# A change to a kernel

A Trainium2 kernel in raw Bass. Each change is traced through the code before it is run; then its result is given, and at the end why.

## The inputs

From the reference program:

~~~python
kernel_name = 'mk_hybrid_d2_jaxref_r4_c755e7'
~~~

The reference program's inputs, by name, type and shape:

~~~text
L0_attn_a_x: float32 [4, 1024, 256]
L0_attn_a_ln_g: float32 [256]
L0_attn_a_ln_b: float32 [256]
L0_attn_a_W_in: float32 [256, 1024]
L0_attn_a_conv_w: float32 [512, 1, 4]
L0_attn_a_conv_b: float32 [512]
L0_attn_a_W_xproj: float32 [512, 48]
L0_attn_a_W_dt: float32 [16, 512]
L0_attn_a_b_dt: float32 [512]
L0_attn_a_A_log: float32 [512, 16]
L0_attn_a_D: float32 [512]
L0_attn_a_W_out: float32 [512, 256]
L0_attn_b_w: float32 [256]
L0_attn_b_u: float32 [256]
L0_attn_b_rk: float32 [256]
L0_attn_b_rv: float32 [256]
L0_attn_b_rr: float32 [256]
L0_attn_b_crk: float32 [256]
L0_attn_b_crr: float32 [256]
L0_attn_b_Wk: float32 [256, 256]
L0_attn_b_Wv: float32 [256, 256]
L0_attn_b_Wr: float32 [256, 256]
L0_attn_b_Wck: float32 [1024, 256]
L0_attn_b_Wcv: float32 [256, 1024]
L0_attn_b_Wcr: float32 [256, 256]
L0_attn_b_ln1_g: float32 [256]
L0_attn_b_ln1_b: float32 [256]
L0_attn_b_ln2_g: float32 [256]
L0_attn_b_ln2_b: float32 [256]
L0_ffn_W_router: float32 [8, 256]
L0_ffn_b_router: float32 [8]
L0_ffn_experts_inter: float32 [8, 256, 1024]
L0_ffn_experts_out: float32 [8, 1024, 256]
L1_attn_a_A_log: float32 [256, 16]
L1_attn_a_D_param: float32 [256]
L1_attn_a_W_delta: float32 [256, 256]
L1_attn_a_b_delta: float32 [256]
L1_attn_a_W_B: float32 [256, 16]
L1_attn_a_W_C: float32 [256, 16]
L1_attn_a_W_router: float32 [256, 4]
L1_attn_a_Wg: float32 [4, 256, 512]
L1_attn_a_Wu: float32 [4, 256, 512]
L1_attn_a_Wd: float32 [4, 512, 256]
L1_attn_a_wn_exp: float32 [4, 512]
L1_attn_a_norm_w: float32 [256]
L1_attn_b_wq: float32 [256, 64]
L1_attn_b_bq: float32 [64]
L1_attn_b_wqc: float32 [64, 128]
L1_attn_b_bqc: float32 [128]
L1_attn_b_wqr: float32 [256, 128]
L1_attn_b_bqr: float32 [128]
L1_attn_b_wkv: float32 [256, 64]
L1_attn_b_bkv: float32 [64]
L1_attn_b_wkr: float32 [256, 128]
L1_attn_b_bkr: float32 [128]
L1_attn_b_wkc: float32 [64, 128]
L1_attn_b_bkc: float32 [128]
L1_attn_b_wv: float32 [64, 256]
L1_attn_b_bv: float32 [256]
L1_attn_b_wo: float32 [256, 256]
L1_attn_b_bo: float32 [256]
L1_ffn_Wr: float32 [256, 16]
L1_ffn_Wg: float32 [16, 256, 128]
L1_ffn_Wu: float32 [16, 256, 128]
L1_ffn_Wd: float32 [16, 128, 256]
L1_ffn_Sg: float32 [256, 256]
L1_ffn_Su: float32 [256, 256]
L1_ffn_Sd: float32 [256, 256]
~~~

## The kernel

This version passes the check below. Parts that the changes do not touch are left out, as marked.

~~~python
import itertools
from contextlib import ExitStack
import numpy as np
import concourse.bass as bass
from concourse import mybir
F32, BF16, I32 = mybir.dt.float32, mybir.dt.bfloat16, mybir.dt.int32
ACT, ALU, AX = mybir.ActivationFunctionType, mybir.AluOpType, mybir.AxisListType
P = 128
NB, L, D = 4, 1024, 256
T_ALL = NB * L
NT = T_ALL // P
DT = D // P
CH = 512
NC = T_ALL // CH
TPC = CH // P
CPB = L // CH
LN_EPS = 1e-5
BAR_B_MAX, H_MAX = 10.0, 10000.0
class Engine:
    def __init__(self, eng, name, stack, nc):
        self.e, self.n, self.seen = eng, 0, {}
        self.sem = stack.enter_context(nc.semaphore("done_" + name))
    def did(self, inst):
        self.n += 1
        inst.then_inc(self.sem, 1)
        return (self.sem, self.n)
    def wait(self, *marks):
        for m in marks:
            if m is None:
                continue
            if type(m) is list:
                self.wait(*m)
                continue
            sem, value = m
            if self.seen.get(sem.name, 0) < value:
                self.e.wait_ge(sem, value)
                self.seen[sem.name] = value
    def own(self):
        return (self.sem, self.n)
class Core:
    def __init__(self, nc, stack):
        self.nc, self.stack = nc, stack
        self.V = Engine(nc.vector, "vector", stack, nc)
        self.S = Engine(nc.scalar, "scalar", stack, nc)
        self.G = Engine(nc.gpsimd, "gpsimd", stack, nc)
        self.T = Engine(nc.tensor, "tensor", stack, nc)
        self.Q = Engine(nc.sync, "sync", stack, nc)
        self.streams, self.stage = {}, 0
        self.chunk_marks = [None] * NC
        self.owed, self.pending = False, None
    def dma(self, queue, out, in_, stream):
        return self.count(queue.e.dma_start(out, in_), stream)
    def count(self, inst, stream):
        if stream not in self.streams:
            self.streams[stream] = [self.stack.enter_context(self.nc.semaphore("dma_" + stream)), 0]
        s = self.streams[stream]
        s[1] += 16
        inst.then_inc(s[0], 16)
        return (s[0], s[1])
    def x_ready(self, c):
        if self.pending is not None:
            self.chunk_marks[c] = self.pending.through(TPC * (c + 1))
        return self.chunk_marks[c]
    def prefetch(self, n=1):
        if self.pending is not None:
            self.pending.prefetch(n)
    def x_is_ready(self):
        self.chunk_marks, self.pending = [self.V.own()] * NC, None
    def start_combine(self, M, ring=TPC):
        if self.owed:
            self.pending, self.owed = Combine(self, M, self.X, ring), False
    def barrier(self):
        marks = [e.own() for e in (self.V, self.S, self.G, self.T) if e.n]
        marks += [(s[0], s[1]) for s in self.streams.values()]
        for e in (self.V, self.S, self.G, self.T, self.Q):
            e.wait(*marks)
class Memory:
    def __init__(self, K):
        self.K, self.stack = K, ExitStack()
        K.stage += 1
        self.tag = f"s{K.stage}_"
    def sb(self, name, shape, dt=F32):
        return self.stack.enter_context(self.K.nc.sbuf_tensor(self.tag + name, shape, dt))
    def ps(self, name, shape, dt=F32):
        return self.stack.enter_context(self.K.nc.psum_tensor(self.tag + name, shape, dt))
    def free(self):
        self.K.barrier()
        self.stack.close()
def mid(ap, n):
    p, c = ap.shape
    return ap.unsqueeze(1).to_broadcast([p, n, c])
def last(ap, n):
    p, a = ap.shape
    return ap.unsqueeze(2).to_broadcast([p, a, n])
def layernorm_stats(K, M, src, n, wait, eps=LN_EPS):
    V, G = K.V, K.G
    st, mv, ve, rs = M.ln
    V.wait(wait)
    for i in range(n):
        V.did(V.e.bn_stats(st[:, i, :], src[:, i, :]))
    V.wait(V.own())
    for i in range(n):
        V.did(V.e.bn_aggr(mv[:, i, :], st[:, i, :]))
    V.wait(V.own())
    G.wait(V.did(V.e.tensor_scalar(ve[:, 0:n], mv[:, 0:n, 1], eps, None, ALU.add)))
    return G.did(G.e.tensor_tensor(rs[:, 0:n], ve[:, 0:n], K.neghalf[:, 0:n], ALU.pow))
def layernorm_apply(K, M, src, dst, n, stats):
    V = K.V
    st, mv, ve, rs = M.ln
    V.wait(stats)
    for i in range(n):
        V.did(V.e.tensor_scalar(dst[:, i, :], src[:, i, :], mv[:, i, 0:1], rs[:, i:i + 1],
                                ALU.subtract, ALU.mult))
    return V.own()
def layernorm_tiles(K, M, src, dst, n, wait):
    return layernorm_apply(K, M, src, dst, n, layernorm_stats(K, M, src, n, wait))
class Statistics:
    def __init__(self, M, i):
        self.ln = (M.sb(f"ln_stats{i}", [P, TPC, 6]), M.sb(f"ln_meanvar{i}", [P, TPC, 2]),
                   M.sb(f"ln_vareps{i}", [P, TPC]), M.sb(f"ln_rstd{i}", [P, TPC]))
def ln_buffers(M, n):
    M.ln = (M.sb("ln_stats", [P, n, 6]), M.sb("ln_meanvar", [P, n, 2]),
            M.sb("ln_vareps", [P, n]), M.sb("ln_rstd", [P, n]))
class Bank:
    def __init__(self, ap):
        self.ap, self.free = ap, None
def rotation(banks):
    turns = itertools.cycle(banks)
    return lambda: next(turns)
class Scan:
    AHEAD, RING = 2, 3
    def __init__(self, K, M, nd, ns):
        self.K, self.M, self.nd, self.ns = K, M, nd, ns
        self.dA = [M.sb(f"dA{i}", [P, nd, CH]) for i in range(self.RING)]
        self.dBu = [M.sb(f"dBu{i}", [P, nd, CH]) for i in range(self.RING)]
        self.Bb = [M.sb(f"Bb{i}", [P, CH]) for i in range(self.RING)]
        self.carry = M.sb("carry", [P, ns, nd])
        self.Bps = M.ps("B_rows", [P, CH])
        self.Cps = M.ps("C_rows", [P, CH])
        self.y = [M.ps(f"y_sum{i}", [P, CH]) for i in range(nd)]
        self.b_copied = self.y_free = None
        self.dbu_done, self.decayed, self.scanned, self.c_made, self.weighed, self.summed, self.b_marks = {}, {}, {}, {}, {}, {}, {}
    def rows_b(self, g, BC3, sel, ready):
        n, r, S, T = g % self.ns, g % self.RING, self.K.S, self.K.T
        T.wait(ready, self.b_copied)
        b_made = T.did(T.e.matmul(self.Bps[:], sel[:, n, :], BC3, start=True, stop=True))
        before = g - self.RING
        S.wait(b_made, self.dbu_done.get(before), self.scanned.get(before))
        self.b_copied = self.b_marks[g] = S.did(S.e.activation(self.Bb[r][:], self.Bps[:], ACT.Copy))
    def inputs(self, g, dt, dtu, A, ready):
        nd, n, r, S, G = self.nd, g % self.ns, g % self.RING, self.K.S, self.K.G
        before = g - self.RING
        S.wait(ready, self.scanned.get(before))
        for d in range(nd):
            S.did(S.e.activation(self.dA[r][:, d, :], dt[:, d, :], ACT.Exp, scale=A[:, d, n:n + 1]))
        self.decayed[g] = S.own()
        G.wait(ready, self.b_marks[g], self.summed.get(before))
        self.dbu_done[g] = G.did(G.e.tensor_tensor(self.dBu[r][:], dtu, mid(self.Bb[r][:], nd), ALU.mult))
    def rows_c(self, g, BC3, sel, ready):
        T, n = self.K.T, g % self.ns
        T.wait(ready, self.weighed.get(g - 1))
        self.c_made[g] = T.did(T.e.matmul(self.Cps[:], sel[:, 16 + n, :], BC3, start=True, stop=True))
    def scan(self, g, general=None):
        nd, V = self.nd, self.K.V
        c, n, r = g // self.ns, g % self.ns, g % self.RING
        V.wait(self.decayed[g], self.dbu_done[g])
        for d in range(nd):
            V.did(V.e.tensor_tensor_scan(
                self.dBu[r][:, d, :], self.dA[r][:, d, :], self.dBu[r][:, d, :],
                0.0 if c % CPB == 0 else self.carry[:, n, d:d + 1], ALU.mult, ALU.add))
        if general is not None:
            general(self, r, n, c)
        self.scanned[g] = V.own()
    def weigh(self, g):
        nd, V, n, r = self.nd, self.K.V, g % self.ns, g % self.RING
        V.wait(self.scanned[g])
        V.did(V.e.tensor_copy(self.carry[:, n, :], self.dBu[r][:, :, CH - 1]))
        V.wait(self.c_made[g], V.own())
        self.weighed[g] = V.did(V.e.tensor_tensor(
            self.dBu[r][:], self.dBu[r][:], mid(self.Cps[:], nd), ALU.mult))
    def total(self, g):
        T, n, r = self.K.T, g % self.ns, g % self.RING
        T.wait(self.weighed[g])
        if n == 0:
            T.wait(self.y_free)
        for d in range(self.nd):
            T.did(T.e.matmul(self.y[d][:], self.K.ident[:], self.dBu[r][:, d, :],
                             start=n == 0, stop=n == self.ns - 1))
        self.summed[g] = T.own()
def run_scan(sc, front, take_y, back, operands, general=None):
    n_side = sum(1 for _ in front(0))
    last_side = sc.ns - 1 - sc.AHEAD
    n_total = NC * sc.ns
    def rows_b(g):
        dt, dtu, BC3, A, sel, ready = operands(g // sc.ns)
        sc.rows_b(g, BC3, sel, ready)
    def rows_c(g):
        dt, dtu, BC3, A, sel, ready = operands(g // sc.ns)
        sc.rows_c(g, BC3, sel, ready)
    def inputs(g):
        dt, dtu, BC3, A, sel, ready = operands(g // sc.ns)
        sc.inputs(g, dt, dtu, A, ready)
# ... lines 203 to 205 left out
    rows_c(0)
    for c in range(NC):
        side = itertools.chain(back(c - 1) if c else (), front(c + 1) if c + 1 < NC else ())
        pairs = -(-(n_side + 6) // 2)
        for n in range(sc.ns):
# ... lines 211 to 234 left out
            if ahead:
                inputs(g + sc.AHEAD)
    take_y(NC - 1)
    for _ in back(NC - 1):
        pass
def split3(K, src, dst, rest, ready):
    V = K.V
    V.wait(ready)
    V.wait(V.did(V.e.tensor_copy(dst[0:96, :], src[0:96, :])))
    V.did(V.e.tensor_tensor(rest[32:64, :], src[32:64, :], dst[32:64, :], ALU.subtract))
    V.wait(V.did(V.e.tensor_tensor(rest[64:96, :], src[64:96, :], dst[64:96, :], ALU.subtract)))
    V.did(V.e.tensor_copy(dst[32:64, :], rest[32:64, :]))
    V.wait(V.did(V.e.tensor_copy(dst[64:96, :], rest[64:96, :])))
    V.wait(V.did(V.e.tensor_tensor(rest[64:96, :], rest[64:96, :], dst[64:96, :], ALU.subtract)))
    return V.did(V.e.tensor_copy(dst[64:96, :], rest[64:96, :]))
def mamba_stage(K, W):
    V, S, G, T, Q = K.V, K.S, K.G, K.T, K.Q
    X = K.X
    DI, NS, R = 512, 16, 16
    ND = DI // P
    M = Memory(K)
# ... lines 256 to 263 left out
    A = M.sb("A", [P, ND, NS])
# ... lines 265 to 300 left out
    def front(c):
# ... lines 302 to 310 left out
        K.x_written[c] = added = V.did(V.e.tensor_tensor(x4, x4, xn[:], ALU.add))
        yield
        yield
        h_ready = layernorm_apply(K, M, xn, xn, TPC, [stats, added])
        yield
        for k in range(DT):
            f = pick()
            T.wait(h_ready, f.free)
            for i in range(TPC):
                T.did(T.e.transpose(f.ap[:, i * P:(i + 1) * P], xn[:, i, k * P:(k + 1) * P], K.ident[:]))
            made = T.own()
            yield
            S.wait(made, st["hT_free"])
            f.free = hT_ready = S.did(S.e.activation(hT[:, k, :], f.ap[:], ACT.Identity,
                                                     bias=lnv[:, k, 1:2], scale=lnv[:, k, 0:1]))
            yield
        V.wait(st["hist"])
        if c % CPB:
            hist = V.did(V.e.tensor_copy(uraw[:, :, 0:3], uraw[:, :, CH:CH + 3]))
        else:
            hist = V.did(V.e.memset(uraw[:, :, 0:3], 0.0))
        for step in range(2 * ND):
            d, is_z = step // 2, step % 2
            e = d + ND * is_z
            f = pick()
            T.wait(hT_ready, f.free)
            for k in range(DT):
                T.did(T.e.matmul(f.ap[:], w_in[:, k, e * P:(e + 1) * P], hT[:, k, :],
                                 start=k == 0, stop=k == DT - 1))
            made = T.own()
            yield
            S.wait(made, hist, st["chunk_done"][r])
            f.free = S.did(S.e.activation(zs[r][:, d, :] if is_z else uraw[:, d, 3:3 + CH], f.ap[:], ACT.Copy))
            if not is_z:
                S.wait(f.free, st["u_free"])
                tapped = S.did(S.e.activation(cv[:, d, :], uraw[:, d, 0:CH], ACT.Identity,
                                              bias=vec[:, d, 4:5], scale=vec[:, d, 0:1]))
                yield
                continue
            V.wait(tapped)
            for t in range(1, 4):
                V.wait(V.did(V.e.scalar_tensor_tensor(cv[:, d, :], uraw[:, d, t:t + CH], vec[:, d, t:t + 1],
                                                      cv[:, d, :], ALU.mult, ALU.add)))
            yield
        st["hT_free"] = T.own()
        st["hist"] = V.own()
        S.wait(st["hist"], S.own())
        S.did(S.e.activation(u[r][:], cv[:], ACT.Silu))
        S.did(S.e.activation(zs[r][:], zs[r][:], ACT.Silu))
        st["u_free"] = S.own()
        yield
        yield
        f = pick()
        T.wait(st["u_free"], f.free)
        for k in range(ND):
            T.did(T.e.matmul(f.ap[0:96, :], w_bc[:, k, :, :].rearrange("p a b -> p (a b)"), u[r][:, k, :],
                             start=k == 0, stop=k == ND - 1))
        made = T.own()
        yield
        split_done = f.free = split3(K, f.ap, BC3[r], rest, [made, st["chunk_done"][r]])
        yield
        f = pick()
        T.wait(f.free)
        for k in range(ND):
            T.did(T.e.matmul(f.ap[0:R, :], w_dtr[:, k, :], u[r][:, k, :], start=k == 0, stop=k == ND - 1))
        made = T.own()
        yield
        S.wait(made)
        f.free = rank_ready = S.did(S.e.activation(dtr[:], f.ap[0:R, :], ACT.Copy))
        yield
        ab = cv
        for d in range(ND):
            f = pick()
            T.wait(f.free, rank_ready)
            T.did(T.e.matmul(f.ap[:], w_dt[:, d * P:(d + 1) * P], dtr[:], start=True, stop=True))
            made = T.own()
            yield
            S.wait(made, st["u_free"])
            absolute = S.did(S.e.activation(ab[:, d, :], f.ap[:], ACT.Abs, bias=vec[:, d, 5:6]))
            V.wait(absolute)
            relu = V.did(V.e.tensor_scalar(dt[r][:, d, :], f.ap[:], vec[:, d, 5:6], 0.0, ALU.add, ALU.max))
            f.free = [absolute, relu]
            yield
        S.wait(S.own())
        S.wait(S.did(S.e.activation(ab[:], ab[:], ACT.Exp, scale=-1.0)))
        S.did(S.e.activation(ab[:], ab[:], ACT.Ln, bias=1.0))
        yield
        yield
        V.wait(S.own(), V.own())
        made = V.did(V.e.tensor_tensor(dt[r][:], dt[r][:], ab[:], ALU.add))
        st["u_free"] = made
        G.wait(made)
        st["ready"][r] = [G.did(G.e.tensor_tensor(dtu[r][:], dt[r][:], u[r][:], ALU.mult)), made, split_done]
        yield
    def take_y(c):
        r = c % 2
        V.wait(sc.summed[(c + 1) * NS - 1])
        for d in range(ND):
            V.did(V.e.scalar_tensor_tensor(u[r][:, d, :], u[r][:, d, :], vec[:, d, 6:7], sc.y[d][:],
                                           ALU.mult, ALU.add))
        sc.y_free = V.own()
    def back(c):
# ... lines 413 to 430 left out
        st["chunk_done"][r] = [T.own(), V.own()]
    K.x_written = [None] * NC
    run_scan(sc, front, take_y, back, lambda c: (dt[c % 2], dtu[c % 2][:], BC3[c % 2][:], A, sel, st["ready"][c % 2]))
    K.x_is_ready()
    M.free()
SLOT_TILES = 80
SLOTS = SLOT_TILES * P
ZERO_ROW = SLOTS
DROPPED = 1 << 20
def channel_major(K, xn, xT, bank, ready, free):
    S, T = K.S, K.T
    marks = []
    for k in range(DT):
        f = bank()
        T.wait(ready, f.free)
        for i in range(TPC):
            T.did(T.e.transpose(f.ap[:, i * P:(i + 1) * P], xn[:, i, k * P:(k + 1) * P], K.ident[:]))
        S.wait(T.own(), free)
        f.free = S.did(S.e.activation(xT[:, k, :], f.ap[:], ACT.Copy))
        marks.append(f.free)
    return marks
class Routing:
    def __init__(self, K, M, E, capacity=None):
        self.K, self.M, self.E, self.cap = K, M, E, capacity
# ... lines 455 to 468 left out
        self.rev = M.sb("reversed_iota", [P, E])
        self.ones = M.sb("route_ones", [P, E])
        if capacity is None:
            self.ej = M.sb("tile_compare", [P, SLOT_TILES, E])
            self.ef = M.sb("tile_expert_f", [P, SLOT_TILES])
            self.tile_expert = M.sb("tile_expert", [P, SLOT_TILES], I32)
    def run(self, made, bias=None, normalise=False):
        K, E = self.K, self.E
        V, S, T = K.V, K.S, K.T
        p, a, b, red, fl = self.p, self.a, self.b, self.red, self.fl
        ranks = ExitStack()
        self.within = ranks.enter_context(K.nc.psum_tensor(self.M.tag + "rank_within_tile", [P, NT, E], F32))
        self.totals = ranks.enter_context(K.nc.psum_tensor(self.M.tag + "tile_totals", [P, NT, E], F32))
        def v(inst):
            V.wait(V.did(inst))
# ... lines 484 to 522 left out
        if self.cap is None:
            v(V.e.tensor_scalar(self.keep[:], mid(K.iota[:, 0:NT], E), float(P), None, ALU.mult))
            v(V.e.tensor_tensor(count[:], last(self.cum[:, :, NT - 1], NT), self.keep[:], ALU.is_gt))
            v(V.e.tensor_reduce(self.nt[:], count[:], AX.X, ALU.add))
            v(V.e.memset(self.ones[:], 1.0))
            v(V.e.tensor_tensor_scan(self.end[:], self.ones[:], self.nt[:], 0.0, ALU.mult, ALU.add))
            v(V.e.tensor_tensor(self.ej[:], last(K.iota[:, 0:SLOT_TILES], E), mid(self.end[:], SLOT_TILES), ALU.is_ge))
            v(V.e.tensor_reduce(self.ef[:], self.ej[:], AX.X, ALU.add))
# ... lines 531 to 567 left out
    def scatter(self, rows, routed):
        K, G = self.K, self.K.G
        G.wait(routed, K.sorted_read)
        for t in range(NT):
            for i in range(2):
                done = K.count(G.e.indirect_dma_start(
                    K.sorted_in, bass.IndirectOffsetOnAxis(ap=self.scatter_to[i][:, t:t + 1], axis=0),
                    rows[:, t, :], None, bounds_check=SLOTS - 1, oob_is_err=False), "scatter")
        return done
class Combine:
    def __init__(self, K, M, into, ring=4):
        self.K, self.into, self.ring, self.at = K, into, ring, 0
        self.got = [[M.sb(f"gathered{i}_{j}", [P, D]) for j in range(2)] for i in range(ring)]
        self.used, self.arrived, self.gathered = [None] * ring, {}, 0
        self.prefetch(ring)
    def prefetch(self, n):
        for t in range(self.gathered, min(self.gathered + n, self.at + self.ring, NT)):
            self.gather(t)
    def gather(self, t):
        G, s = self.K.G, t % self.ring
        self.gathered = t + 1
        G.wait(self.used[s])
        for i in range(2):
            self.arrived[t] = self.K.count(G.e.indirect_dma_start(
                self.got[s][i][:], None, self.K.sorted_out,
                bass.IndirectOffsetOnAxis(ap=self.K.pick_row[i][:, t:t + 1], axis=0),
                bounds_check=SLOTS, oob_is_err=False), f"gather{s}")
    def through(self, end, ready=None):
        V, step = self.K.V, min(self.ring, TPC)
# ... lines 597 to 611 left out
def moe0_stage(K, W):
    V, S, G, T, Q = K.V, K.S, K.G, K.T, K.Q
    E, I = 8, 1024
    CAP = -(-T_ALL * 5 // (4 * E))
    CT = CAP // P
    KI = I // P
    M = Memory(K)
    lns = [Statistics(M, i) for i in range(2)]
    R = Routing(K, M, E, CAP)
# ... lines 621 to 631 left out
    def load_expert(e):
        r = e % 2
        Q.wait(freed[r])
        K.dma(Q, w_in[r][:], W["L0_ffn_experts_inter"][e].rearrange("(k p) i -> p k i", p=P), f"expert{r}")
        return K.dma(Q, w_out[r][:], W["L0_ffn_experts_out"][e].rearrange("(k p) i -> p k i", p=P), f"expert{r}")
# ... lines 637 to 640 left out
    stats = layernorm_stats(K, lns[0], K.X[:, 0:TPC, :], TPC, K.x_ready(0))
    for c in range(NC):
        r = c % 2
        tiles = slice(TPC * c, TPC * (c + 1))
        if c + 1 < NC:
            ahead = layernorm_stats(K, lns[1 - r], K.X[:, TPC * (c + 1):TPC * (c + 2), :], TPC, K.x_ready(c + 1))
        normed = layernorm_apply(K, lns[r], K.X[:, tiles, :], xn[:, tiles, :], TPC, stats)
# ... lines 648 to 661 left out
    HALF = CAP // 2
# ... lines 663 to 665 left out
    def load_rows(e):
        r = e % 2
        Q.wait(rows_free[r])
        rows_here[r] = K.dma(Q, rows[r][:], K.sorted_in[e * CAP:(e + 1) * CAP, :].rearrange("(t p) c -> p t c", p=P), f"rows{r}")
# ... lines 670 to 728 left out
    K.sorted_read = [rows_here[0], rows_here[1]]
    K.owed = True
    M.free()
def do(E, issue, *marks):
    E.wait(*marks)
    return E.did(issue())
def run_lanes(chunk, n, skew, lanes=2):
    active, started, since = [], 0, skew
    while active or started < n:
        if started < n and len(active) < lanes and since >= skew:
            active.append(chunk(started))
            started += 1
            since = 0
        since += 1
        for g in list(active):
            if next(g, "end") == "end":
                active.remove(g)
class Lane:
    def __init__(self, ln, xn, hh, xa, mx, pp, aa, m0, k, v, sr, kw, ea, eb, rr, d1, scr):
        self.ln, self.done = ln, None
        self.xn, self.hh, self.xa, self.mx, self.pp, self.aa, self.m0 = xn, hh, xa, mx, pp, aa, m0
        self.k, self.v, self.sr, self.kw, self.ea, self.eb, self.rr = k, v, sr, kw, ea, eb, rr
        self.d1, self.scr = d1, scr
def rwkv_stage(K, W):
    V, S, G, T, Q = K.V, K.S, K.G, K.T, K.Q
    X = K.X
    HID = 4 * D
    KH = HID // P
    NEG = -1e38
    M = Memory(K)
# ... lines 759 to 770 left out
    MIX = {"k": 2, "v": 3, "r": 4, "ck": 5, "cr": 6}
# ... lines 772 to 777 left out
    def lane(i):
        shapes = {n: [P, TPC, D] for n in ("xn", "hh")}
        shapes.update({n: [P, DT, 1 + CH] for n in ("xa", "mx", "pp", "aa")})
        shapes.update({n: [P, DT, CH] for n in ("m0", "k", "v", "sr", "kw", "ea", "eb", "rr", "d1")})
        shapes["scr"] = [P, 2, D]
        ln = tuple(M.sb(f"l{i}_{n}", sh) for n, sh in (("st", [P, TPC, 6]), ("mv", [P, TPC, 2]),
                                                       ("ve", [P, TPC]), ("rs", [P, TPC])))
        return Lane(ln, **{n: M.sb(f"l{i}_{n}", sh) for n, sh in shapes.items()})
# ... lines 786 to 790 left out
    def to_channels(src, dst, gain, bias, ready, free):
        marks = []
        for k in range(DT):
            f = for_transposes()
            T.wait(ready, f.free)
            for i in range(TPC):
                T.did(T.e.transpose(f.ap[:, i * P:(i + 1) * P], src[:, i, k * P:(k + 1) * P], K.ident[:]))
            f.free = do(S, lambda: S.e.activation(dst[:, k, 1:], f.ap[:], ACT.Identity,
                                                  bias=vec[:, k, bias:bias + 1], scale=vec[:, k, gain:gain + 1]),
                        T.own(), free)
            marks.append(f.free)
        return marks
    def mix_before(xa, dst, kind, ready, free):
        m = MIX[kind]
        for k in range(DT):
            mark = do(S, lambda: S.e.activation(dst[:, k, :], xa[:, k, 0:CH], ACT.Copy, scale=omr[:, k, m:m + 1]),
                      ready, free)
        return mark
    def mix_now(xa, dst, kind, ready):
        m = MIX[kind]
        for k in range(DT):
            mark = do(V, lambda: V.e.scalar_tensor_tensor(
                dst[:, k, :], xa[:, k, 1:], vec[:, k, m:m + 1], dst[:, k, :], ALU.mult, ALU.add), ready)
        return mark
    prev = {}
    carry = {n: [M.sb(f"carry_{n}{i}", [P, DT, 1]) for i in range(2)] for n in ("xa", "mx", "rr", "pp", "aa", "xb")}
    def start_column(name, buf, c, value, free=None):
        if c % CPB == 0:
            return do(V, lambda: V.e.memset(buf[:, :, 0:1], value), free)
        return do(V, lambda: V.e.tensor_copy(buf[:, :, 0:1], carry[name][(c - 1) % 2][:]), prev[name], free)
    def save_column(name, ap, c, ready):
        prev[name] = do(V, lambda: V.e.tensor_copy(carry[name][c % 2][:], ap), ready)
    def chunk(c):
        b = lanes[c % 2]
        x4 = X[:, TPC * c:TPC * (c + 1), :]
# ... lines 826 to 842 left out
        for kind, to in (("k", b.m0), ("v", b.ea), ("r", b.eb)):
# ... lines 844 to 846 left out
        for kind, to in (("k", b.m0), ("v", b.ea), ("r", b.eb)):
# ... lines 848 to 866 left out
        for f, d, to, of, mark in made:
# ... lines 868 to 944 left out
        save_column("xb", b.mx[:, :, CH:], c, list(xb_ready))
        xb_ready.append(col)
        begun_k = mix_before(b.mx, b.m0, "ck", xb_ready, read)
        begun_r = mix_before(b.mx, b.k, "cr", xb_ready, d1)
        yield
        mk = mix_now(b.mx, b.m0, "ck", [begun_k] + xb_ready)
        mr = mix_now(b.mx, b.k, "cr", [begun_r] + xb_ready)
        yield
        made, relu, sq = {}, {}, {}
        for h in range(KH + 2):
            if h >= 2:
                sq[h - 2] = do(V, lambda: V.e.tensor_tensor(kc[:, h - 2, :], kc[:, h - 2, :], kc[:, h - 2, :], ALU.mult),
                               relu[h - 2])
            if 1 <= h <= KH:
                f, mark = made[h - 1]
                relu[h - 1] = f.free = do(S, lambda: S.e.activation(kc[:, h - 1, :], f.ap[:], ACT.Relu), mark, kc_free[0])
            if h < KH:
                f = for_products()
                T.wait(mk, f.free)
                for k in range(DT):
                    T.did(T.e.matmul(f.ap[:], w_ck[:, k, h * P:(h + 1) * P], b.m0[:, k, :],
                                     start=k == 0, stop=k == DT - 1))
                made[h] = (f, T.own())
            yield
        scr_free, gate = [None, None], {}
        for i in range(TPC + 2):
            if i >= 2:
                f, scr = made[i - 2][0], b.scr[:, i % 2, :]
                prod = f.free = do(V, lambda: V.e.tensor_tensor(scr, scr, f.ap[:, D:2 * D], ALU.mult), gate[i - 2])
                scr_free[i % 2] = do(V, lambda: V.e.tensor_tensor(x4[:, i - 2, :], x4[:, i - 2, :], scr, ALU.add), prod, grown)
            if 1 <= i <= TPC:
                f, mark = made[i - 1]
                gate[i - 1] = do(S, lambda: S.e.activation(b.scr[:, (i - 1) % 2, :], f.ap[:, 0:D], ACT.Sigmoid),
                                 mark, scr_free[(i - 1) % 2])
            if i < TPC:
                f = for_output()
                T.wait(mr, sq[KH - 1], f.free)
                for k in range(DT):
                    T.did(T.e.matmul(f.ap[:, 0:D], b.k[:, k, i * P:(i + 1) * P], w["cr"][:, k, :],
                                     start=k == 0, stop=k == DT - 1))
                for h in range(KH):
                    T.did(T.e.matmul(f.ap[:, D:2 * D], kc[:, h, i * P:(i + 1) * P], w_cv[:, h, :],
                                     start=h == 0, stop=h == KH - 1))
                made[i] = (f, T.own())
                kc_free[0] = T.own()
            yield
        b.done = [V.own(), S.own(), G.own(), T.own()]
    SKEW = 20
    run_lanes(chunk, NC, SKEW)
    K.x_is_ready()
    M.free()
def expert_tiles(K, M, R, E, F, w_gu, w_d, routed, scattered, rms=False):
    V, S, G, T, Q = K.V, K.S, K.G, K.T, K.Q
    FK = F // P
    n_tiles = 2 * NT + E
    wide = 2 * F > CH
    RING = 4
    rows = [M.sb(f"rows{i}", [P, D]) for i in range(RING)]
    xT = [M.sb(f"rowsT{i}", [P, DT, P]) for i in range(2)]
    act = [M.sb(f"act{i}", [P, F]) for i in range(2)]
    mid_ = [M.sb(f"mid{i}", [P, F]) for i in range(2)]
    midT = [M.sb(f"midT{i}", [P, FK, P]) for i in range(2)]
    out = [M.sb(f"result{i}", [P, D]) for i in range(RING)]
    sq = M.sb("squares", [P, F])
    ss = [M.sb(f"sum_squares{i}", [P, 1]) for i in range(4)]
    rs = [M.sb(f"inverse_rms{i}", [P, 1]) for i in range(4)]
    if wide:
        tb = [Bank(M.ps("transposed", [P, CH]))]
        gb = [Bank(M.ps(f"gate_up{i}", [P, 2 * CH])) for i in range(2)]
        hb = [Bank(M.ps("mid_transposed", [P, CH]))]
        ob = [Bank(M.ps("result_sum", [P, CH]))]
    else:
        tb, gb, hb, ob = ([Bank(M.ps(f"{n}{i}", [P, CH])) for i in range(n_b)]
                          for n, n_b in (("transposed", 1), ("gate_up", 2), ("mid_transposed", 1), ("result_sum", 1)))
    gu_flat = w_gu[:].rearrange("p e k f -> p (e k f)")
    d_flat = w_d[:].rearrange("p e k c -> p (e k c)")
    rows_here, rows_free = {}, [None] * RING
    xT_ready, xT_free, mid_ready, mid_free, midT_ready, midT_free = {}, [None] * 2, {}, [None] * 2, {}, [None] * 2
    rs_ready, stored, expert = {}, [None] * RING, {}
    Q.wait(scattered)
    T.wait(routed)
    def load(j):
        Q.wait(rows_free[j % RING])
        rows_here[j] = K.dma(Q, rows[j % RING][:], K.sorted_in[j * P:(j + 1) * P, :], f"rows{j % RING}")
    def transpose(j):
        b = tb[j % len(tb)]
        T.wait(rows_here[j], b.free)
        for k in range(DT):
            T.did(T.e.transpose(b.ap[:, k * P:(k + 1) * P], rows[j % RING][:, k * P:(k + 1) * P], K.ident[:]))
        rows_free[j % RING] = T.own()
        b.free = xT_ready[j] = do(S, lambda: S.e.activation(
            xT[j % 2][:], b.ap[:, 0:DT * P].rearrange("p (k q) -> p k q", k=DT), ACT.Copy), T.own(), xT_free[j % 2])
    def up(j):
        b = gb[j % len(gb)]
        expert[j] = T.e.value_load(R.tile_expert[0:1, j:j + 1], min_val=0, max_val=E - 1)
        T.wait(xT_ready[j], b.free)
# ... lines 1041 to 1058 left out
    def turn(j):
        b = hb[j % len(hb)]
        T.wait(mid_ready[j], b.free)
        for k in range(FK):
            T.did(T.e.transpose(b.ap[:, k * P:(k + 1) * P], mid_[j % 2][:, k * P:(k + 1) * P], K.ident[:]))
        mid_free[j % 2] = T.own()
        b.free = midT_ready[j] = do(V, lambda: V.e.tensor_copy(
            midT[j % 2][:], b.ap[:, 0:F].rearrange("p (k q) -> p k q", k=FK)), T.own(), midT_free[j % 2])
# ... lines 1067 to 1095 left out
    K.sorted_read = [rows_here[j] for j in range(n_tiles - RING, n_tiles)]
    return stored
def ssm1_stage(K, W):
    V, S, G, T, Q = K.V, K.S, K.G, K.T, K.Q
    X, E, F, NS = K.X, 4, 512, 16
    M = Memory(K)
    R = Routing(K, M, E)
# ... lines 1103 to 1110 left out
    A = M.sb("A", [P, DT, NS])
# ... lines 1112 to 1206 left out
        def v(inst):
            V.wait(V.did(inst))
# ... lines 1209 to 1251 left out
    def take_y(c):
        r = c % 2
        V.wait(sc.summed[(c + 1) * NS - 1], st["y_read"][r])
        for d in range(DT):
            V.did(V.e.scalar_tensor_tensor(y[r][:, d, :], xT[r][:, d, :], vec[:, d, 1:2], sc.y[d][:],
                                           ALU.mult, ALU.add))
        sc.y_free = st["done"][r] = V.own()
# ... lines 1259 to 1283 left out
    M = M0
# ... lines 1285 to 1298 left out
    G.wait(expert_tiles(K, M, R, E, F, w_gu, w_d, routed, scattered, rms=True))
    V.wait(scattered)
    own = Combine(K, M, y_rows)
    sums, rt = M.sb("y_sums", [P, NT]), M.sb("y_rms", [P, NT])
    sq = M.sb("y_squares", [P, D])
    def normalise(tiles, ready):
        V.wait(ready)
        for t in range(tiles.start, tiles.stop):
            do(V, lambda: V.e.scalar_tensor_tensor(X[:, t, :], y_rows[:, t, :], rt[:, t:t + 1], X[:, t, :],
                                                   ALU.mult, ALU.add))
    behind = None
    for c in range(NC):
        tiles = slice(TPC * c, TPC * (c + 1))
        S.wait(own.through(tiles.stop))
# ... lines 1313 to 1324 left out
def moe1_stage(K, W):
    V, S, G, T, Q = K.V, K.S, K.G, K.T, K.Q
    X, E, F, FS = K.X, 16, 128, 256
    M = Memory(K)
    R = Routing(K, M, E)
# ... lines 1330 to 1345 left out
    MS = Memory(K)
    xT = [MS.sb(f"xT{i}", [P, DT, CH]) for i in range(NC)]
    hs = [MS.sb(f"shared_act{i}", [P, FS // P, CH]) for i in range(2)]
    hm = [MS.sb(f"shared_mid{i}", [P, FS // P, CH]) for i in range(2)]
# ... lines 1350 to 1352 left out
    stats = layernorm_stats(K, lns[0], X[:, 0:TPC, :], TPC, K.x_ready(0))
    for c in range(NC):
        r = c % 2
        tiles = slice(TPC * c, TPC * (c + 1))
        if c + 1 < NC:
            ahead = layernorm_stats(K, lns[1 - r], X[:, TPC * (c + 1):TPC * (c + 2), :], TPC, K.x_ready(c + 1))
        normed = layernorm_apply(K, lns[r], X[:, tiles, :], xn[:, tiles, :], TPC, stats)
# ... lines 1360 to 1367 left out
    act_free, mid_free = [None, None], [None, None]
    for c in range(NC):
        r = c % 2
        for f in range(FS // P):
# ... lines 1372 to 1398 left out
    K.owed = True
    M.free()
def attention_stage(K, W):
    V, S, G, T, Q = K.V, K.S, K.G, K.T, K.Q
    X = K.X
    HD, HU, DC = 16, 8, 64
    KT = L // P
    Q_PARTS, K_PARTS = (0, 0, 1, 0, 2, 1), (0, 1, 0, 2, 0, 1)
    ROWS = 6 * HD
    M = Memory(K)
    ln_buffers(M, TPC)
    w = {}
    for n, rows, c in (("wq", D, DC), ("wkv", D, DC), ("wqr", D, P), ("wqr_turned", D, P), ("wkr", D, P),
                       ("wkr_turned", D, P), ("wo", D, D)):
        w[n] = M.sb("w_" + n, [P, DT, c])
        K.dma(Q, w[n][:], W["attn_" + n].rearrange("(k p) c -> p k c", p=P), "weights")
    for n, c in (("wqc", P), ("wkc", P), ("wv", D)):
        w[n] = M.sb("w_" + n, [DC, c])
        K.dma(Q, w[n][:], W["attn_" + n], "weights")
    b64 = M.sb("latent_biases", [DC, 2])
    b128 = M.sb("biases", [P, 6])
    bv, bo = M.sb("bv", [P, D]), M.sb("bo", [P, D])
    cos, sin = M.sb("cos", [P, L]), M.sb("sin", [P, L])
    ident_bf = M.sb("ident_bf", [P, P], BF16)
    mask_qk, mask_kq = M.sb("mask_qk", [P, P], BF16), M.sb("mask_kq", [P, P], BF16)
    for to, n in ((b64, "attn_b64"), (b128, "attn_b128"), (bv, "attn_bv"), (bo, "attn_bo"), (cos, "const_cos"),
                  (sin, "const_sin"), (ident_bf, "const_ident_bf"), (mask_qk, "const_mask_qk"),
                  (mask_kq, "const_mask_kq")):
        loaded = K.dma(Q, to[:], W[n], "weights")
    for e in (V, S, G, T):
        e.wait(loaded)
    xT = M.sb("xT", [P, DT, L])
    latent = {"q": M.sb("latent_q", [DC, L]), "k": M.sb("latent_k", [DC, L])}
    pre = M.sb("pre_gelu", [P, L])
    full = M.sb("activated", [P, L])
    xn = full[:].rearrange("p (a c) -> p a c", a=TPC)
    parts = {n: M.sb("parts_" + n, [P, 3, L], BF16) for n in "qk"}
    QS = [M.sb(f"queries{i}", [ROWS + 3, HU, L], BF16) for i in range(2)]
    KS = [M.sb(f"keys{i}", [ROWS + 3, HU, L], BF16) for i in range(2)]
    V1 = [M.sb(f"values{i}", [P, KT, HU, 32]) for i in range(2)]
    mx = M.sb("maxima", [P, KT, HU, 2])
    mn = M.sb("minus_max", [P, KT * HU])
    mT = M.sb("max_rows", [KT * HU, P])
    mP = M.sb("max_parts", [KT * HU, 3, P], BF16)
    PT = [M.sb(f"weights_T{i}", [P, 4, CH]) for i in range(2)]
    oT = M.sb("out_T", [P, CH])
    rec = M.sb("reciprocal", [P, 4, 4])
    O = M.sb("out_rows", [P, KT, D])
    oTT, oTT_free = [M.sb(f"out_channels{i}", [P, DT, P]) for i in range(2)], [None, None]
    dram = {n: K.nc.dram_tensor(f"parts_of_{n}", [3, P, L], BF16, kind="Internal").ap() for n in "qk"}
    dram_m = K.nc.dram_tensor("parts_of_max", [3, HU, KT, P], BF16, kind="Internal").ap()
    st_ = [M.ps(f"scores_T{i}", [P, 2, CH]) for i in range(2)]
    sb2 = [Bank(M.ps(f"scores{i}", [P, CH])) for i in range(2)]
    ob, mb = Bank(M.ps("out_sum", [P, CH])), Bank(M.ps("misc", [P, CH]))
    for i in range(2):
        V.did(V.e.memset(V1[i][:], 0.0))
        V.did(V.e.memset(KS[i][ROWS:ROWS + 3, :, :], 1.0))
    V.wait(V.own())
    for i in range(2):
        V.did(V.e.memset(V1[i][:, :, :, HD], 1.0))
    V.did(V.e.memset(mx[:], -1e38))
    V.wait(V.own())
    for e in (S, T, Q):
        e.wait(V.own())
    unit_done = [None, None]
    ready = {}
    st = {"staged": {"q": None, "k": None}, "mx": None, "m_stored": None, "part_free": None}
    def unit_a(u):
        b, ct, r = u // DT, u % DT, u % 2
        spare = [mb] + sb2
        turns = itertools.cycle(spare)
        if ct == 0:
            for c2 in range(CPB):
                c = b * CPB + c2
                stats = layernorm_stats(K, M, X[:, TPC * c:TPC * (c + 1), :], TPC, K.x_ready(c))
                yield
                V.wait(st.get("full_free"))
                normed = layernorm_apply(K, M, X[:, TPC * c:TPC * (c + 1), :], xn, TPC, stats)
                yield
                for k in range(DT):
                    f = next(turns)
                    T.wait(normed, f.free)
                    for i in range(TPC):
                        T.did(T.e.transpose(f.ap[:, i * P:(i + 1) * P], xn[:, i, k * P:(k + 1) * P], K.ident[:]))
                    st["full_free"] = T.own()
                    f.free = x_here = do(S, lambda: S.e.activation(xT[:, k, c2 * CH:(c2 + 1) * CH], f.ap[:], ACT.Copy),
                                         T.own(), st["part_free"])
                K.prefetch(2)
                yield
            for j, (n, wn) in enumerate((("q", "wq"), ("k", "wkv"))):
                for c2 in range(CPB):
                    f = next(turns)
                    T.wait(x_here, f.free)
                    for k in range(DT):
                        T.did(T.e.matmul(f.ap[0:DC, :], w[wn][:, k, :], xT[:, k, c2 * CH:(c2 + 1) * CH],
                                         start=k == 0, stop=k == DT - 1))
                    K.prefetch()
                    f.free = latent_here = do(S, lambda: S.e.activation(
                        latent[n][:, c2 * CH:(c2 + 1) * CH], f.ap[0:DC, :], ACT.Gelu, bias=b64[:, j:j + 1]),
                        T.own(), st["part_free"])
                yield
            T.wait(latent_here)
        for j, n in enumerate("qk"):
            if ct == 0:
                for c2 in range(CPB):
                    cs, f = slice(c2 * CH, (c2 + 1) * CH), next(turns)
                    T.wait(f.free)
                    T.did(T.e.matmul(f.ap[:], w["wqc" if n == "q" else "wkc"][:], latent[n][:, cs], start=True, stop=True))
                    f.free = made = do(S, lambda: S.e.activation(full[:, cs], f.ap[:], ACT.Gelu, bias=b128[:, j:j + 1]),
                                       T.own(), st.get("full_free"))
                yield
# ... lines 1510 to 1535 left out
            st["staged"][n] = K.dma(Q, dram[n].rearrange("a c t -> c a t"), pt[:], "stage_" + n)
            to, order = (QS[r], Q_PARTS) if n == "q" else (KS[r], K_PARTS)
            Q.wait(st["staged"][n], unit_done[r])
            for i, part in enumerate(order):
# ... lines 1540 to 1556 left out
        for _ in range(3):
# ... lines 1558 to 1561 left out
        for h in range(HU):
            for qt in range(KT):
                for half in range(qt // 4 + 1):
# ... lines 1565 to 1568 left out
                    T.wait(f.free)
                    T.did(T.e.matmul(f.ap[:, 0:n_keys], QS[r][0:ROWS, h, qt * P:(qt + 1) * P],
                                     KS[r][0:ROWS, h, half * CH:half * CH + n_keys], start=True, stop=not diagonal))
                    if diagonal:
                        T.did(T.e.matmul(f.ap[:, n_keys - P:n_keys], ident_bf[:], mask_qk[:], start=False, stop=True))
# ... lines 1574 to 1590 left out
        Q.wait(st["m_stored"])
        st["m_stacked"] = K.dma(Q, QS[r][ROWS:ROWS + 3, :, :], dram_m.rearrange("a h q t -> a h (q t)"), f"stack_m{r}")
        ready[u] = [v_ready, st["m_stacked"], st["stacked_q"], st["stacked_k"]]
        yield
    score_free, pt_free, pt_n = [None, None], [None, None], [0]
    o_read = [None]
    def unit_b(u):
# ... lines 1598 to 1601 left out
        def product(hg, qh, kt, pt, slot, weighed):
            last_kt = 4 * qh + 3
            o = max(0, kt * P - qh * CH)
            T.wait(weighed, ob.free if kt == 0 else None)
            for j in range(4):
                T.did(T.e.matmul(ob.ap[32 * j:32 * j + 32, o:CH], V1[r][:, kt, hg * 4 + j, :],
                                 pt[:, j, o:CH], start=kt == 0, stop=kt == last_kt))
            pt_free[slot] = T.own()
            if kt == last_kt:
                ob.free = taken = do(S, lambda: S.e.activation(oT[:], ob.ap[:], ACT.Copy), T.own(), st.get("oT_free"))
                later.append(lambda: finish(hg, qh, taken))
# ... lines 1613 to 1626 left out
        for hg, qh, kt in steps:
# ... lines 1628 to 1632 left out
            for pair in range(2):
                T.wait(score_free[pair])
                for j in range(2):
                    h = hg * 4 + pair * 2 + j
                    T.did(T.e.matmul(st_[pair][:, j, o:CH], KS[r][:, h, kt * P:(kt + 1) * P],
                                     QS[r][:, h, qh * CH + o:(qh + 1) * CH], start=True, stop=not diagonal))
                    if diagonal:
# ... lines 1640 to 1680 left out
    K.start_combine(M, ring=2)
# ... lines 1682 to 1684 left out
    for _ in unit_a(0):
# ... lines 1686 to 1690 left out
        for _ in unit_b(u):
# ... lines 1692 to 1696 left out
        for _ in side:
# ... lines 1698 to 1700 left out
STAGES = {"mamba": mamba_stage, "moe0a": moe0_stage, "moe0b": moe0_stage,
          "rwkv": rwkv_stage, "ssm1": ssm1_stage, "moe1a": moe1_stage, "moe1b": moe1_stage,
          "attn": attention_stage}
ORDER = ["mamba", "moe0a", "rwkv", "moe0b", "ssm1", "moe1a", "attn", "moe1b"]
def zero_rows(K, ready):
    K.Q.wait(ready, K.zeros_made)
    for s0 in range(0, SLOT_TILES, 8):
        for to in (K.sorted_in, K.sorted_out):
            K.dma(K.Q, to[s0 * P:(s0 + 8) * P, :].rearrange("(p a) (b c) -> p (a b) c", p=P, b=2),
                  mid(K.zeros[:], 16), "zeros")
    K.sorted_read = K.dma(K.Q, K.sorted_out[SLOTS:SLOTS + 1, :].rearrange("a (b c) -> (a b) c", b=2),
                          K.zeros[0:2, :], "zeros")
def build_program(nc, W, x_in, out, stages):
    with ExitStack() as stack:
        K = Core(nc, stack)
        K.X = stack.enter_context(nc.sbuf_tensor("residual", [P, NT, D], F32))
        K.ident = stack.enter_context(nc.sbuf_tensor("identity", [P, P], F32))
        K.neghalf = stack.enter_context(nc.sbuf_tensor("neghalf", [P, NT], F32))
# ... lines 1719 to 1721 left out
        x_tiles, out_tiles = (ap.rearrange("(t p) c -> p t c", p=P) for ap in (x_in, out))
        for c in range(NC):
            tiles = slice(TPC * c, TPC * (c + 1))
            queue, stream = (K.Q, "x") if c == 0 else (K.S, f"x{c}")
            K.chunk_marks[c] = K.dma(queue, K.X[:, tiles, :], x_tiles[:, tiles, :], stream)
        K.iota, K.before, K.ones_bf = (stack.enter_context(nc.sbuf_tensor(n, [P, P], t)) for n, t in
                                       (("iota", F32), ("before", BF16), ("ones_bf", BF16)))
        K.dma(K.Q, K.iota[:], W["const_iota"], "const")
        K.dma(K.Q, K.before[:], W["const_before"], "const")
        consts = K.dma(K.Q, K.ones_bf[:], W["const_ones"], "const")
        K.sorted_in = nc.dram_tensor("sorted_rows", [SLOTS, D], F32, kind="Internal").ap()
        K.sorted_out = nc.dram_tensor("sorted_results", [SLOTS + 1, D], F32, kind="Internal").ap()
        K.pick_weight, K.pick_row = ([stack.enter_context(nc.sbuf_tensor(f"{n}{i}", [P, NT], t)) for i in range(2)]
                                     for n, t in (("pick_weight", F32), ("pick_row", I32)))
        K.zeros = stack.enter_context(nc.sbuf_tensor("zeros", [P, D // 2], F32))
        K.zeros_made = K.V.did(K.V.e.memset(K.zeros[:], 0.0))
        if stages[0] != "mamba":
            zero_rows(K, None)
        for e in (K.V, K.S, K.G, K.T):
            e.wait(consts, half)
        for s in stages:
            STAGES[s](K, W)
        M = Memory(K)
        K.start_combine(M, ring=2 * TPC)
        for c in range(NC):
            tiles = slice(TPC * c, TPC * (c + 1))
            K.Q.wait(K.x_ready(c))
            K.prefetch(TPC)
            K.dma(K.Q, out_tiles[:, tiles, :], K.X[:, tiles, :], "out")
        M.free()
def prepare(inputs):
    bf16 = mybir.dt.np(BF16)
    a = {k: np.asarray(v) for k, v in inputs.items()}
    x = np.ascontiguousarray(a.pop("L0_attn_a_x").reshape(T_ALL, D))
    def cols(v):
        return v.reshape(-1, P).T
    W = {k: np.ascontiguousarray(a["L0_attn_a_" + k[10:]]) for k in
         ("L0_attn_a_W_in", "L0_attn_a_W_out", "L0_attn_a_W_dt", "L0_attn_a_W_xproj", "L0_attn_a_A_log")}
    conv = a["L0_attn_a_conv_w"][:, 0, :]
    W["mamba_vectors"] = np.ascontiguousarray(np.stack(
        [cols(conv[:, t]) for t in range(4)]
        + [cols(a["L0_attn_a_" + n]) for n in ("conv_b", "b_dt", "D", "D")], axis=-1))
    W["mamba_ln"] = np.ascontiguousarray(np.stack([cols(a["L0_attn_a_ln_g"]), cols(a["L0_attn_a_ln_b"])], axis=-1))
    W["const_identity"] = np.eye(P, dtype=np.float32)
    sel = np.zeros((96, 32, P), np.float32)
    for j in range(32):
        sel[[j, 32 + j, 64 + j], j, :] = 1
    W["const_selectors"] = sel.astype(bf16)
    iota = np.arange(P, dtype=np.float32)
    W["const_iota"] = np.tile(iota, (P, 1))
    W["const_before"] = (iota[:, None] < iota[None, :]).astype(bf16)
    W["const_ones"] = np.ones((P, P), bf16)
    W["L0_router_T"] = np.ascontiguousarray(a["L0_ffn_W_router"].T)
    W["L0_router_bias"] = np.ascontiguousarray(np.broadcast_to(a["L0_ffn_b_router"], (P, 8)))
    for k in ("k", "v", "r", "cr", "ck", "cv"):
        W[f"rwkv_W{k}_T"] = np.ascontiguousarray(a["L0_attn_b_W" + k].T)
    W["rwkv_vectors"] = np.ascontiguousarray(np.stack([cols(a["L0_attn_b_" + n]) for n in (
        "w", "u", "rk", "rv", "rr", "crk", "crr", "ln1_g", "ln1_b", "ln2_g", "ln2_b", "w")], axis=-1))
    W["ssm_vectors"] = np.ascontiguousarray(np.stack([cols(a["L1_attn_a_b_delta"]), cols(a["L1_attn_a_D_param"])], axis=-1))
    W["L1_norm_w"] = np.ascontiguousarray(np.broadcast_to(a["L1_attn_a_norm_w"], (P, D)))
    W["L1_inner_gain"] = np.ascontiguousarray(a["L1_attn_a_wn_exp"].reshape(4, 4, P).transpose(2, 0, 1))
    for k in ("W_delta", "W_router", "W_B", "W_C", "A_log", "Wg", "Wu", "Wd"):
        W["L1_attn_a_" + k] = a["L1_attn_a_" + k]
    for k in ("Wr", "Wg", "Wu", "Wd", "Sg", "Su", "Sd"):
        W["L1_ffn_" + k] = a["L1_ffn_" + k]
    at = {k[10:]: v for k, v in a.items() if k.startswith("L1_attn_b_")}
    for k in ("wq", "wkv", "wqr", "wkr", "wqc", "wkc", "wv", "wo"):
        W["attn_" + k] = at[k]
    turn = lambda v: np.concatenate([v[..., P // 2:], v[..., :P // 2]], axis=-1)
    W["attn_wqr_turned"], W["attn_wkr_turned"] = (np.ascontiguousarray(turn(at[k])) for k in ("wqr", "wkr"))
    W["attn_b64"] = np.ascontiguousarray(np.stack([at["bq"], at["bkv"]], axis=-1))
    W["attn_b128"] = np.ascontiguousarray(np.stack(
        [at["bqc"], at["bkc"], at["bqr"], turn(at["bqr"]), at["bkr"], turn(at["bkr"])], axis=-1))
    for k in ("bv", "bo"):
        W["attn_" + k] = np.ascontiguousarray(np.broadcast_to(at[k], (P, D)))
    inv_freq = (1.0 / np.float32(10000.0) ** (np.arange(0, P, 2, dtype=np.float32) / np.float32(P))).astype(np.float32)
    freqs = np.arange(L, dtype=np.float32)[:, None] * inv_freq[None, :]
    W["const_cos"] = np.ascontiguousarray(np.cos(np.concatenate([freqs, freqs], -1)).T.astype(np.float32))
    W["const_sin"] = np.ascontiguousarray(np.sin(np.concatenate([-freqs, freqs], -1)).T.astype(np.float32))
    W["const_ident_bf"] = np.eye(P).astype(bf16)
    above = iota[:, None] < iota[None, :]
    W["const_mask_qk"] = np.where(above, -1e30, 0).astype(bf16)
    W["const_mask_kq"] = np.where(above.T, -1e30, 0).astype(bf16)
    for k in ("L0_ffn_experts_inter", "L0_ffn_experts_out"):
        W[k] = a[k]
    return x, W
def kernel(**inputs):
    import concourse.bacc as _bacc
    from concourse.bass_utils import run_bass_kernel_spmd as _run
    nc = _bacc.Bacc("TRN2", target_bir_lowering=False, num_devices=1)
    x, W = prepare(inputs)
    arrays = {"in_x": x, **{"in_" + k: np.ascontiguousarray(v) for k, v in W.items()}}
    aps = {k: nc.dram_tensor(k, v.shape, mybir.dt.from_np(v.dtype), kind="ExternalInput").ap()
           for k, v in arrays.items()}
    out = nc.dram_tensor("out_x", (T_ALL, D), F32, kind="ExternalOutput").ap()
    build_program(nc, {k: aps["in_" + k] for k in W}, aps["in_x"], out, ORDER)
    r = _run(nc, [arrays], core_ids=[0])
    return r.results[0]["out_x"].reshape(NB, L, D)
~~~

## The check

Each version is built for the chip and then run in the instruction-level simulator with its race detector on. The run must end, and the outputs must be finite and agree with the reference within bounds. A version can fail by a data race, a semaphore race, a deadlock, NaN or inf, wrong values, a read of memory that it has not written, or a refusal by the build. The simulator fills memory that was never written with NaN and refuses most reads of bytes that still belong to an earlier tile.

## Change 1, to the kernel above

~~~diff
--- before.py
+++ after.py
@@ -358,8 +358,8 @@
         S.did(S.e.activation(u[r][:], cv[:], ACT.Silu))
         S.did(S.e.activation(zs[r][:], zs[r][:], ACT.Silu))
         st["u_free"] = S.own()
-        yield
-        yield
+        for _ in range(4):
+            yield
         f = pick()
         T.wait(st["u_free"], f.free)
         for k in range(ND):
@@ -989,8 +989,7 @@
                 kc_free[0] = T.own()
             yield
         b.done = [V.own(), S.own(), G.own(), T.own()]
-    SKEW = 20
-    run_lanes(chunk, NC, SKEW)
+    run_lanes(chunk, NC, skew=17)
     K.x_is_ready()
     M.free()
 def expert_tiles(K, M, R, E, F, w_gu, w_d, routed, scattered, rms=False):
@@ -1452,14 +1451,14 @@
     ob, mb = Bank(M.ps("out_sum", [P, CH])), Bank(M.ps("misc", [P, CH]))
     for i in range(2):
         V.did(V.e.memset(V1[i][:], 0.0))
-        V.did(V.e.memset(KS[i][ROWS:ROWS + 3, :, :], 1.0))
+        ones_here = K.dma(Q, KS[i][ROWS:ROWS + 3, :, :], W["const_ones_rows"], "ones_rows")
     V.wait(V.own())
     for i in range(2):
         V.did(V.e.memset(V1[i][:, :, :, HD], 1.0))
     V.did(V.e.memset(mx[:], -1e38))
     V.wait(V.own())
     for e in (S, T, Q):
-        e.wait(V.own())
+        e.wait(V.own(), ones_here)
     unit_done = [None, None]
     ready = {}
     st = {"staged": {"q": None, "k": None}, "mx": None, "m_stored": None, "part_free": None}
@@ -1770,6 +1769,7 @@
     iota = np.arange(P, dtype=np.float32)
     W["const_iota"] = np.tile(iota, (P, 1))
     W["const_before"] = (iota[:, None] < iota[None, :]).astype(bf16)
+    W["const_ones_rows"] = np.ones((3, 8, L), bf16)
     W["const_ones"] = np.ones((P, P), bf16)
     W["L0_router_T"] = np.ascontiguousarray(a["L0_ffn_W_router"].T)
     W["L0_router_bias"] = np.ascontiguousarray(np.broadcast_to(a["L0_ffn_b_router"], (P, 8)))
~~~

### Trace

1. Hunks in order.
   - (a) mamba `front`: after the two Silu activations, two bare yields become `for _ in range(4): yield`. No buffer, bank or semaphore is named.
   - (b) `rwkv_stage`: `SKEW = 20` goes and `run_lanes(chunk, NC, skew=17)` comes. This moves the interleaving over the lane buffers, `kc`, `carry` and the PSUM rotations.
   - (c) attention: the V memset of `KS[i][96:99, :, :]` becomes two Q DMAs on stream "ones_rows".
   - (d) S, T and Q wait on `V.own()` and also on `ones_here`.
   - (e) `prepare` adds `const_ones_rows`, (3, 8, 1024) bf16.

2. Hunk (a): could the longer generator leave part of `front(c+1)` unissued when `inputs` of the next chunk needs `st["ready"][r]`? The budget is computed: `n_side = sum(1 for _ in front(0))`, then `pairs = -(-(n_side + 6) // 2)`. The printed yields of `front` go from 40 to 42, so `n_side` rises by 2 and `pairs` by exactly 1. The loop that spends `pairs` is left out, yet its budget follows the count.

3. Hunk (a), ordering: could the two extra gaps move a read ahead of its write? After the gap come `f = pick()` and `T.wait(st["u_free"], f.free)`. `st["u_free"]` was set before the gap. Inside the gap only scan work of chunk c is issued, and it uses `dt`, `dtu` and `BC3` at index c % 2, while `front(c+1)` holds the other index. `take_y(c)` comes after the scans of chunk c and writes `u[c % 2]`. No bank is held across the gap, because the next `pick()` follows it. The gap adds no hazard.

4. Hunk (b), start rounds: `since` is set to 0 at a start and bumped once per round, so chunk 1 starts exactly 17 rounds after chunk 0. Chunk 2 needs a free lane as well: if a chunk takes N rounds it starts at max(N, 34), which is at least 17 after chunk 1. Chunk 3 needs chunk 1 gone and 17 rounds since chunk 2. The smallest distance is 17 everywhere. `skew` is a real parameter name of `run_lanes`, and no printed later line reads `SKEW`.

5. Hunk (b), shared `kc`: can chunk c+1 overwrite `kc` before chunk c's last matmul is recorded? Let h=0 of chunk c be round R. The Relu writes fall in R+1 to R+8 and the squares in R+2 to R+9. The output matmuls i=0..3 fall in R+10 to R+13, each setting `kc_free[0] = T.own()`. Chunk c+1 reaches h=0 at R+17 at the earliest and its first Relu at R+18, with `mark, kc_free[0]`. That mark covers the matmul of R+13. Five rounds are left.

6. Hunk (b), banks: `for_products` is picked at h and gets `f.free` at h+1. `for_output` is picked at i and gets `f.free` at i+2, so the last is at R+15. Chunk c+1 enters these two printed loops at R+17 and R+27, both after the releases. Whether another phase of the other lane uses the same rotation lies in left-out lines; it cannot be settled here.

7. Hunk (b), carries: `save_column("xb", ...)` of chunk c must be issued before `start_column` of c+1, which sits at its own position plus at least 17 rounds. The xb save stands just before the `ck` mix. The start columns are in left-out lines. `carry[name][c % 2]` is reused after two chunks, both its reader and its writer are on V, the reader in chunk c-1 is issued earlier, and V waits for its own marks in between (`V.wait(V.own())` in `layernorm_stats`).

8. Hunk (c), shape and legality: the destination is [3, 8, 1024] bf16 in SBUF on partitions 96 to 98. The source is DRAM (3, 8, 1024) bf16, so there is no cast, which the Trainium skill (DMA: Bandwidth & Descriptors) reserves for GpSimd. Dim 0 carries the partitions. `kernel` declares every key of W as an ExternalInput, so the name resolves.

9. Hunk (c), stale slot: could the DMA land while moe1a still uses those bytes? `Memory.free` calls `barrier`, where Q waits on all engine marks and all streams before the space is released. Q issues this DMA after that.

10. Hunks (c) and (d), completion: two DMAs share one semaphore, bringing it to 16 and then 32. `ones_here` is the second mark, value 32. Intermediate values are ambiguous as the same page warns, but 32 is the full sum of both, so both have landed. The readers of rows 96 to 98 are T matmuls such as `KS[r][:, h, ...]`; T waits for 32 first. Q's later stacking goes through `KS[r]` after its own wait. V keeps `V.wait(V.own())` between the zeros of `V1` and its ones column, so dropping the KS memset loses no order there.

11. Every printed wait names a mark issued earlier, so no cycle forms. The riskiest new access is the DMA write of the KS ones rows, closed by `e.wait(V.own(), ones_here)`. The remaining risk is the new lane phase against the unseen rwkv rotations and start columns. The forecast is a pass.

Verdict before the run: it passes the check (chance of passing: 84 in 100).

### Result

The version passed the check.

## Why change 1 passed

A near version failed with a semaphore race:

~~~text
SemaphoreRace: Activation (I-35134) waits for semaphore $114 dma_weights >= 1120, which can be met by SP (I-35101) (incremented it to 832), SP (I-35102) (incremented it to 848), SP (I-35103) (incremented it to 864), SP (I-35104) (incremented it to 880), SP (I-35105) (incremented it to 896), SP (I-35106) (incremented it to 912), SP (I-35107) (incremented it to 928), SP (I-35108) (incremented it to 944), SP (I-35109) (incremented it to 960), SP (I-35110) (incremented it to 976), SP (I-35111) (incremented it to 992), SP (I-35112) (incremented it to 1008), SP (I-35113) (incremented it to 1024), SP (I-35114) (incremented it to 1040), SP (I-35115) (incremented it to 1056), SP (I-35116) (incremente [cut]
~~~

From that version to this one:

~~~diff
--- before.py
+++ after.py
@@ -1452,5 +1452,5 @@
     for i in range(2):
         V.did(V.e.memset(V1[i][:], 0.0))
-        ones_here = K.dma(Q, KS[i][ROWS:ROWS + 3, :, :], W["const_ones_rows"], "weights")
+        ones_here = K.dma(Q, KS[i][ROWS:ROWS + 3, :, :], W["const_ones_rows"], "ones_rows")
     V.wait(V.own())
     for i in range(2):
~~~

The place most easily broken is the semaphore on which the two new ones-row DMAs count. In the near version they used "weights". Attention issues 7 + 3 + 9 = 19 DMAs there, and 19 × 16 = 304 takes the count from 816 to 1120. That is the value of `loaded` in `e.wait(loaded)`, and the message names an Activation wait for `dma_weights >= 1120` with SP increments starting at 832.

The sync queue has no wait between the last weight DMA and the ones-row DMAs, so those would add toward 1136 and 1152 while weights are still landing. Their increments could then meet 1120 early. The list is cut after 1056, so it is only likely that it names the ones-row DMAs.

The stream "ones_rows" gives them their own semaphore. Nothing follows `loaded` on "weights" in the printed lines. `e.wait(V.own(), ones_here)` waits for 32, the full sum of both DMAs, so rows 96 to 98 are written before the tensor engine reads them.

The deciding rule is in the message and in the Trainium skill's DMA page: in-flight DMAs sharing a semaphore can fill a count meant for an earlier one. The new yields and the skew of 17 passed in the simulator; their effect on a chip is not run.

The trace in hindsight. The forecast was right. Step 10 decided it: two DMAs, a wait for 32, and 32 is the full sum. Recounted: 40 to 42 printed yields in `front`, starts at least 17 rounds apart, last `kc` read at R+13 against a first Relu write at R+18, and 32 for `ones_here`. Step 10 did not say why a stream apart from "weights" matters, namely that `e.wait(loaded)` stands at the last count of that stream up to there, which the ones-row DMAs would add to while weights are still landing. Steps 2, 6 and 7 rested partly on left-out lines: the loop that spends `pairs`, the other uses of the rwkv rotations, and the positions of the start columns. The pass settles those doubts for the simulator only.

To carry over. When a memset is replaced by a DMA, check that its stream's semaphore carries no earlier wait that the new increments could meet while ordered neither after that wait nor after the increments it counts, and that its own wait equals the full sum of every DMA issued on that stream up to there, any later one being ordered after that wait or after the DMAs it counts.
